# A change to a kernel

A Trainium2 kernel in Tile. Each change is traced through the code before it is run; then its result is given, and at the end why.

## The inputs

From the reference program:

~~~python
kernel_name = 'mk_adj_preln_d4_adj_256_5be0ea'
~~~

The reference program's inputs, by name, type and shape:

~~~text
x: float32 [4096, 256]
adj: int32 [4096, 4096]
L0_gnn_W: float32 [256, 256]
L0_gnn_a: float32 [4, 128]
L1_gnn_W: float32 [256, 256]
L1_gnn_a: float32 [512, 1]
L2_gnn_weights: float32 [4, 256, 64]
L2_gnn_biases: float32 [4, 64]
L2_gnn_phis: float32 [4, 128, 1]
L3_gnn_Wq: float32 [256, 256]
L3_gnn_bq: float32 [256]
L3_gnn_Wk: float32 [256, 256]
L3_gnn_bk: float32 [256]
L3_gnn_Wv: float32 [256, 256]
L3_gnn_bv: float32 [256]
~~~

## The kernel

This version passes the check below. Parts that the changes do not touch are left out, as marked.

~~~python
from contextlib import ExitStack
import concourse.bass as bass
import concourse.tile as tile
from concourse import mybir
from concourse.bass import ts
from concourse.masks import make_identity
from concourse._compat import with_exitstack
F32 = mybir.dt.float32
F16 = mybir.dt.float16
BF16 = mybir.dt.bfloat16
I32 = mybir.dt.int32
AF = mybir.ActivationFunctionType
ALU = mybir.AluOpType
AX = mybir.AxisListType
PSUM = bass.MemoryType.PSUM
DRAM = bass.MemoryType.DRAM
P = 128
D = 256
KC = D // P
IB = 512
SUB = IB // P
JG = 4
EPS = 1e-5
NEG = -(2.0**100)
TO_L3 = 1e4 * 2.0**-100
LAG = 3
U32 = mybir.dt.uint32
F8 = mybir.dt.float8e4
CH = 256
TOPK = 24
CAPS = [
    23, 14, 13, 12, 12, 11, 11, 10, 10, 10, 9, 9, 9, 9, 9, 8,
    8, 8, 8, 7, 7, 7, 7, 6, 6, 6, 6, 5, 5, 5, 4, 3,
]
KEPT = 15
MORE = CAPS[0] - KEPT
MARK = 4096.0
PAIR = D * 8
FAR = -1e30
W = 264
WL = W + TOPK
ORDER = [0, 30] + [b for k in range(1, 15) for b in (k, 30 - k)] + [15, 31]
LATE = [
    (30, 31), (28, 29), (26, 27), (0,), (24, 25), (1,), (2,), (3, 4), (23,), (5, 6), (7, 8),
    (9,), (10, 11), (12, 13), (14,), (15, 16), (17, 18), (19, 20), (21, 22),
]
RING = 36 * 512
AT_ONCE = 8
EARLY = 6
OWN = 2 * D + 12
# ... lines 51 to 56 stand in the diff
        self.ctx, self.tc, self.nc = ctx, tc, tc.nc
        self.x_in, self.adj, self.out = x, adj, out
        self.n = x.shape[0]
        self.nt = self.n // P
    def run(self, w0, a0, w1, a1, w2, b2, phi2, wq, bq, wk, bk, wv, bv):
        tc, nc = self.tc, self.nc
        with ExitStack() as ctx:
            const = self.const = ctx.enter_context(tc.tile_pool(name="s_const", bufs=1))
            self.dram = ctx.enter_context(tc.tile_pool(name="s_dram", bufs=1, space=DRAM))
            self.work = ctx.enter_context(tc.tile_pool(name="s_work", bufs=1))
            nc.scalar.preload_act_table_set("natural_log_exp_and_others")
            E = mybir.EngineType
            with tc.manual_schedule(engines={E.PE, E.DVE, E.Activation, E.SP}):
                self.given = (w1, a1, w2, b2, phi2, wq, bq, wk, bk, wv, bv)
                self.lists(w0, a0)
            return self.layers()
    def constants(self):
        nc, const = self.nc, self.const
        self.ident = const.tile([P, P], F32, name="s_ident")
        make_identity(nc, self.ident)
        self.ident_bf = const.tile([P, P], BF16, name="s_ident_bf")
        nc.vector.tensor_copy(self.ident_bf, self.ident)
        self.mark = const.tile([P, P], BF16, name="s_mark")
        nc.vector.tensor_scalar(self.mark, self.ident, MARK, None, ALU.mult)
        self.below = const.tile([P, P], BF16, name="s_below")
        ones = self.ones = const.tile([P, P], BF16, name="s_ones")
        nc.vector.memset(ones, 1.0)
        nc.vector.memset(self.below, -1.0)
        nc.gpsimd.affine_select(
            out=self.below, in_=self.below, pattern=[[-1, P]], compare_op=ALU.is_ge, fill=0.0,
            base=0, channel_multiplier=1,
        )
        self.eps = const.tile([P, 1], F32, name="s_eps")
        nc.vector.memset(self.eps, EPS)
        self.over = self.const.tile([P, 1], F32, name="s_over_mark")
        nc.vector.memset(self.over, -MARK)
        self.none = self.const.tile([P, 1], F32, name="s_none_n")
        nc.vector.memset(self.none, float(n))
    def load_w(self, name, w):
        w_sb = self.const.tile([P, KC, D], F32, name=f"s_w_{name}")
        if len(w.shape) == 3:
            for c in range(KC):
                self.nc.sync.dma_start(
                    out=w_sb[:, c, :].rearrange("p (h f) -> p h f", h=4),
                    in_=w[:, ts(c, P), :].rearrange("h p f -> p h f"),
                )
        else:
            self.nc.sync.dma_start(out=w_sb, in_=w.rearrange("(c p) f -> p c f", p=P))
        return w_sb
    def extended(self, name, w, a, H, bias=None):
        nc, const = self.nc, self.const
        per = D // H
        we = const.tile([P, KC, W], F32, name=f"s_we_{name}")
        nc.gpsimd.memset(we[:, :, D:W], 0.0)
        if len(w.shape) == 3:
            for c in range(KC):
                nc.sync.dma_start(
                    out=we[:, c, 0:D].rearrange("p (h f) -> p h f", h=4),
                    in_=w[:, ts(c, P), :].rearrange("h p f -> p h f"),
                )
        else:
            nc.sync.dma_start(out=we[:, :, 0:D], in_=w.rearrange("(c p) f -> p c f", p=P))
        ab = self.work.tile([P, 2, H, per], F32, name=f"s_a_{name}", tag="ab", bufs=2)
        for k in range(2):
            nc.sync.dma_start(
                out=ab[:, k], in_=a[:, k * per : (k + 1) * per].partition_broadcast(P)
            )
        be = None
        rows = [(we[:, c, :]) for c in range(KC)]
        if bias is not None:
            be = const.tile([P, W], F32, name=f"s_be_{name}")
            nc.sync.dma_start(
                out=be[:, 0:D].rearrange("p (h f) -> p h f", h=4), in_=bias.partition_broadcast(P)
            )
            rows.append(be)
        yield
        for i, r in enumerate(rows):
            if i and H == 4:
                yield
            for k, at in ((1, D), (0, D + H)):
# ... lines 137 to 141 left out
        yield we, be
    def weights(self):
# ... lines 144 to 146 left out
        next(second)
        third = self.extended("l2", w2, phi2, 4, bias=b2)
        next(third)
# ... lines 150 to 159 left out
        yield
        self.we1, _ = next(second)
        *_, (self.we2, self.be2) = third
        nc.scalar.activation(self.wq, self.wq, AF.Copy, scale=0.125)
        nc.scalar.activation(self.bqkv[:, 0:D], self.bqkv[:, 0:D], AF.Copy, scale=0.125)
        yield
# ... lines 166 to 173 left out
        both = self.pool.tile([P, 2, EARLY, W], F32, name="s_none", tag="g", bufs=4)
        both = both.rearrange("p u k w -> p (u k w)")
# ... lines 176 to 185 left out
    def lists(self, w0, a0):
        tc, nc, nt, n = self.tc, self.nc, self.nt, self.n
        self.ok = self.const.tile([P, 8], F32, name="s_ok")
        nc.vector.memset(self.ok, 1.0)
        with ExitStack() as ctx:
# ... lines 191 to 196 left out
            self.sums = self.pool.tile([P, nt, 4], F32, name="s_sums", bufs=1)
# ... lines 198 to 200 left out
    def scan(self, w0, a0):
        nc, nt, n = self.nc, self.nt, self.n
# ... lines 203 to 206 left out
        def load(upto):
            while state["load"] < min(upto, 4 * nt):
# ... lines 209 to 212 left out
        def cast(upto):
            while state["cast"] < min(upto, 4 * nt):
# ... lines 215 to 218 left out
                nc.scalar.activation(
                    low[r][:, quarter(q)], raw.pop(q), AF.Copy, saturate=False,
                    accum_out=self.sums[:, r, h : h + 1],
# ... lines 222 to 239 left out
        def stats(g):
            norms[g] = self.norms_of(self.pool, xl(g), 4, f"t{g}")
            for k in range(4):
                next(norms[g])
        def roots(g):
            next(norms[g])
        def scaled(g):
            scale[g] = next(norms[g])
        bring(0)
        first = self.extended("l0", w0, a0, 4)
        next(first)
# ... lines 251 to 266 left out
        def run(engine, at):
            for work in todo[engine].pop(at, ()):
                work()
        def table(u):
# ... lines 271 to 282 left out
            yield
# ... lines 284 to 286 left out
            yield
# ... lines 288 to 299 left out
            yield
        made = {}
        def tick(k):
            if k < 2 * groups:
                made[k] = table(k)
            for u in (k, k - 1, k - 2):
                if u in made:
                    next(made[u])
# ... lines 308 to 314 left out
        for j in range(nt // 2):
            plan("act", 8 * j + 8, lambda j=j: self.number(j))
            stages = self.early(j)
            step = lambda stages=stages: next(stages)
# ... lines 319 to 326 left out
        plan("pe", steps + 1, lambda: next(sorting))
        plan("dve", steps + 2, lambda: next(sorting))
# ... lines 329 to 331 left out
        def mark(at):
# ... lines 333 to 338 left out
            if g == 3:
                self.merge(r, cand.pop(r))
# ... lines 341 to 350 left out
        for at in range(8, end + 1):
            if at == steps - 16:
                next(later)
# ... lines 354 to 369 left out
        next(later)
        self.checks()
    def constants(self):
        nc, const, pool = self.nc, self.const, self.pool
        nt, n = self.nt, self.n
# ... lines 375 to 413 left out
        Q = TOPK + 1
        self.num = pool.tile([P, Q], F32, name="s_num", bufs=1)
        nc.gpsimd.iota(
            self.num, pattern=[[-1, Q]], base=TOPK, channel_multiplier=0,
# ... lines 418 to 428 left out
        nc.gpsimd.affine_select(
            out=self.below, in_=self.below, pattern=[[-1, P]], compare_op=ALU.is_ge, fill=0.0,
# ... lines 431 to 461 left out
    def apart(self, j):
        nc = self.nc
        top = self.top.pop(j)
# ... lines 465 to 484 left out
        nc, nt, n = self.nc, self.nt, self.n
# ... lines 486 to 489 left out
    def early(self, j):
# ... lines 491 to 500 left out
        yield
# ... lines 502 to 516 left out
        yield
        nc.vector.tensor_reduce(tot, p.rearrange("p u k h -> p u h k"), AX.X, ALU.add)
        me = pool.tile([P, 2, D], F32, name=f"s_mee_{j}", tag="mee", bufs=2)
        nc.vector.tensor_tensor(
            me.rearrange("p u (h d) -> p u h d", h=H),
# ... lines 522 to 524 left out
        for u in range(2):
            yield
# ... lines 527 to 530 left out
        yield
        acc = self.pp.tile([P, IB], F32, name=f"s_ae_{j}", tag="ps")
        acc = acc.rearrange("p (u d) -> p u d", u=2)
        nc.tensor.matmul(acc, lhsT=self.ident, rhs=me, start=True, stop=False)
        yield
        for k in range(E):
# ... lines 537 to 539 left out
            yield
        nc.scalar.copy(two[:, :, D : 2 * D], acc)
        yield
    def norms_of(self, pool, x, m, name, minus=None):
        nc = self.nc
        mv = pool.tile([P, m, 2], F32, name=f"s_mv_{name}", tag=f"mv{m}", bufs=2)
        for k in range(m):
# ... lines 547 to 549 left out
            if m > 1:
                yield None
# ... lines 552 to 560 left out
        yield None
# ... lines 562 to 571 left out
        yield rn
    def sort(self):
        nc, nt = self.nc, self.nt
# ... lines 575 to 577 left out
        nc.vector.tensor_reduce(edges, self.sums, AX.X, ALU.add)
# ... lines 579 to 581 left out
        Q = TOPK + 1
# ... lines 583 to 585 left out
        hot = lst.tile([P, Q, nt], BF16, name="s_hot", bufs=1)
        nc.vector.tensor_tensor(
            hot, deg.unsqueeze(1).to_broadcast([P, Q, nt]),
            num.unsqueeze(2).to_broadcast([P, Q, nt]), ALU.is_equal,
        )
        hf = hot.rearrange("p q t -> p (q t)")
        parts = [(a, min(a + IB, Q * nt)) for a in range(0, Q * nt, IB)]
# ... lines 593 to 599 left out
        yield
        run = self.ran = wide("s_run")[:, : Q * nt].rearrange("p (q t) -> p q t", q=Q)
        rf = run.rearrange("p q t -> p (q t)")
        place = wide("s_where")[:, : Q * nt]
        for (a, b), bank in zip(parts, total):
# ... lines 605 to 608 left out
        for (a, b), bank in zip(parts, rank):
# ... lines 610 to 612 left out
        nc.vector.tensor_reduce(posf, place.rearrange("p (q t) -> p t q", q=Q), AX.X, ALU.add)
# ... lines 614 to 616 left out
        yield
# ... lines 618 to 633 left out
        nc, nt, ok, found, lst = self.nc, self.nt, self.ok, self.found, self.pool
# ... lines 635 to 650 left out
        nc, tc, nt, n = self.nc, self.tc, self.nt, self.n
# ... lines 652 to 672 left out
    def own_rows(self, i, after=None):
# ... lines 674 to 685 left out
        nc, nt, n, near = self.nc, self.nt, self.n, self.near
# ... lines 687 to 828 left out
    def normed(self, pool, xt, name):
# ... lines 830 to 844 left out
        yield None
        h = pool.tile([P, D], F32, name=f"s_h_{name}", tag="h", bufs=2)
        act(h, xt, AF.Relu, bias=at, scale=r)
        yield h
    def turned(self, pool, h, name):
# ... lines 850 to 856 left out
        yield None
# ... lines 858 to 861 left out
        yield ht
    def bank(self, name):
        if self.groups is None:
            return self.pp.tile([P, IB], F32, tag="ps", name=name)
        k = self.free.pop(0)
# ... lines 867 to 873 left out
    def writes(self, m):
# ... lines 875 to 879 left out
        for o in self.written:
            if o is not self.latest:
                self.tc.declare_no_dep(m.ins, o, reason="TensorE's own, and read in between")
# ... lines 883 to 897 left out
    def covered(self, g, start, size):
        for a, b, some in self.ever:
            if a < start + size and start < b:
                for o in some:
                    self.tc.declare_no_dep(g, o, reason="its block's last is waited for")
    def behind(self, got, product):
        for f in got:
            self.tc.declare_no_dep(product.ins, f, reason="VectorE's products come in between")
        return product
# ... lines 907 to 927 left out
    def layers(self):
        tc, nc, nt = self.tc, self.nc, self.nt
        with ExitStack() as ctx:
            big = self.big = ctx.enter_context(tc.tile_pool(name="s_big", bufs=1))
# ... lines 932 to 938 left out
            self.rows = [rx[:, b, D : D + W] for b in range(nt)]
# ... lines 940 to 942 left out
            self.ring = big.tile([P, RING], F32, name="s_ring")
# ... lines 944 to 970 left out
    def late(self):
        nc, pool, nt, H = self.nc, self.pool, self.nt, 4
        slots = RING // W
        ring = self.ring[:, : slots * W].rearrange("p (k w) -> p k w", w=W)
        todo, held, at, past, got = list(range(len(LATE))), {}, 0, self.past, {}
        exps, sums, behind, turning, rows = {}, {}, {}, {}, {}
# ... lines 977 to 994 left out
        def deliver():
            while pending:
                b = pending.pop(0)
# ... lines 998 to 1001 left out
                self.tc.declare_no_dep(s, group="rows", reason="places differ")
                self.tc.add_to_no_dep_group("rows", s)
                self.told.append(s)
        def fill(i):
            nonlocal at
            deliver()
            while todo and todo[0] <= i + 4:
                m, K = size(todo[0])
                s = (at if at + m * K <= slots else 0) if K else 0
                if any(s < e and b < s + m * K for b, e in held.values()):
                    return
                j = todo.pop(0)
                low, high = s * W, (s + m * K) * W
                ends = [e for a, b, e in past if a < high and low < b]
                past[:] = [(a, b, e) for a, b, e in past if not (a < high and low < b)]
                for u, b in enumerate(LATE[j]):
                    for k in range(K):
                        last[j] = g = take(
                            ring[:, s + u * K + k, :], self.tab[0],
                            self.near[:, b, EARLY + k : EARLY + k + 1],
                        )
                        got.setdefault(j, []).append(g)
                        if u == k == 0:
                            for _, end in ends:
                                self.tc.add_manual_dep(
                                    g, end.name,
                                    mybir.DependencyInfo(
                                        mybir.DependencyClass.Sync, mybir.DependencyReason.DATA
                                    ),
                                    reason="the group's slots are free",
                                )
                        self.covered(g, (s + u * K + k) * W, W)
                last.setdefault(j, last.get(j - 1))
                if j + 2 < len(LATE) and j > 2:
                    self.own_rows(j + 2, last[j - 1])
                held[j] = (s, s + m * K)
                at = s + m * K if K else at
        def gathered(i):
            m, K = size(i)
            return ring[:, held[i][0] : held[i][1], :].rearrange("p (n k) w -> p n k w", n=m)
        def scores(i):
            m, K = size(i)
            if K == 0:
                return
            e = pool.tile([P, 2 * 9 * H], F32, name=f"s_e_0_{i}", tag="e0", bufs=3)
            flat = e[:, : m * (K + 1) * H]
            e = flat.rearrange("p (n k h) -> p n k h", n=m, h=H)
            most, src = part(i, 2 * D, 2 * D + H), part(i, 2 * D + H, 2 * D + 2 * H)
            near = e[:, :, :K, :]
            nc.vector.tensor_tensor(
                near, gathered(i)[:, :, :, D : D + H],
                src.unsqueeze(2).to_broadcast([P, m, K, H]), ALU.add,
            )
            nc.vector.scalar_tensor_tensor(near, near, 0.2, near, ALU.mult, ALU.max)
            nc.scalar.copy(e[:, :, K, :], most)
            by_head = e.rearrange("p n k h -> p n h k")
            top = pool.tile([P, 2, H], F32, name=f"s_m_0_{i}", tag="m0", bufs=3)[:, :m, :]
            nc.vector.tensor_reduce(top, by_head, AX.X, ALU.max)
            nc.vector.tensor_tensor(
                by_head, by_head, top.unsqueeze(3).to_broadcast([P, m, H, K + 1]), ALU.subtract
            )
            p = self.shares[:, ts(self.turns % 2, TOPK * H)][:, : m * (K + 1) * H]
            self.turns += 1
            nc.scalar.activation(p, flat, AF.Exp)
            exps[i] = p.rearrange("p (n k h) -> p n k h", n=m, h=H)
        def weigh(i):
# ... lines 1068 to 1070 left out
            me = pool.tile([P, 2, D], F32, name=f"s_me_0_{i}", tag="me0", bufs=4)[:, :m, :]
# ... lines 1072 to 1074 left out
            else:
                p = exps.pop(i)
# ... lines 1077 to 1086 left out
            nc.vector.tensor_tensor(
                by_heads(me), by_heads(early),
                share.unsqueeze(3).to_broadcast([P, m, H, D // H]), ALU.mult,
            )
            if K == 0:
                sums[i] = me
                return
            acc = self.pacc.tile([P, 2, D], F32, tag="acc", name=f"s_acc_0_{i}")[:, :m, :]
            nc.tensor.matmul(acc, lhsT=self.ident, rhs=me, start=True, stop=False)
            g, some = gathered(i), []
            for u in range(m):
                for k0 in range(0, K, AT_ONCE):
# ... lines 1099 to 1105 left out
                    self.covered(scaled.ins, (held[i][0] + u * K + k0) * W, (k1 - k0) * W)
# ... lines 1107 to 1112 left out
            sums[i] = acc
            start, end = held[i]
            past.append((start * W, end * W, (some[:-1], some[-1])))
            self.ever.append((start * W, end * W, some[:-1]))
        def settle(i):
            m, _ = size(i)
            xt, acc = part(i, 0, D), sums.pop(i)
# ... lines 1120 to 1122 left out
            yield
            nc.vector.scalar_tensor_tensor(ex, ex, 0.0, xt, ALU.min, ALU.add)
            nc.vector.scalar_tensor_tensor(xt, acc, 0.0, ex, ALU.max, ALU.add)
            norm = self.norms_of(pool, xt if m > 1 else xt[:, 0, :], m, f"0_{i}", self.minus)
            for _ in range(m if m > 1 else 0):
                next(norm)
            next(norm)
            yield
            rn = next(norm)
# ... lines 1132 to 1141 left out
            yield
# ... lines 1143 to 1147 left out
            yield
# ... lines 1149 to 1154 left out
            yield
        steps = {}
        def go_on(i):
            if 0 <= i < len(LATE):
                if i not in steps:
                    steps[i] = settle(i)
                next(steps[i])
        for i in range(len(LATE) + 3):
            fill(i)
# ... lines 1164 to 1167 left out
            if i < len(LATE):
                scores(i)
# ... lines 1170 to 1173 left out
            if i < len(LATE):
                weigh(i)
                del held[i]
            go_on(i - 1)
        deliver()
    def layer(self, l):
        nc, nt, vs = self.nc, self.nt, {}
        wide = (W, WL, W, 2 * D)[l]
        slots = RING // wide
        ring = self.ring[:, : slots * wide].rearrange("p (k w) -> p k w", w=wide)
        todo, held, at = list(ORDER), {}, 0
# ... lines 1185 to 1187 left out
        def next_in_line(i):
            nonlocal last
# ... lines 1190 to 1193 left out
        def fill(i):
            nonlocal at
            while todo and nt - len(todo) <= i + AHEAD:
# ... lines 1197 to 1201 left out
                if any(s < e and b < s + room for b, e in held.values()) or (
                    l == 3 and len(held) > 3
                ):
                    return
                todo.pop(0)
                if l == 3:
                    vs[j] = self.pool.tile([P, D], F32, name=f"s_vself_{j}", tag="vself", bufs=5)
                    nc.sync.dma_start(out=vs[j], in_=self.tab[3][ts(j, P), D:])
                ends = [
                    e for a, b, e in past if a < (s + room) * wide and s * wide < b
                ]
                past[:] = [
                    (a, b, e) for a, b, e in past if not (a < (s + room) * wide and s * wide < b)
                ]
                for k in range(K):
                    at_k = self.near[:, j, k : k + 1]
                    g = self.fetch(ring[:, s + k, :], self.tab[l], at_k).ins
                    next_in_line(g)
                    self.got.setdefault((l, j), []).append(g)
                    if k == 0:
                        for _, last in ends:
                            self.tc.add_manual_dep(
                                g, last.name,
                                mybir.DependencyInfo(
                                    mybir.DependencyClass.Sync, mybir.DependencyReason.DATA
                                ),
                                reason="the block's slots are free",
                            )
                    self.covered(g, (s + k) * wide, wide)
                    for told in self.told:
                        self.tc.add_manual_dep(
                            g, told.name,
                            mybir.DependencyInfo(
                                mybir.DependencyClass.Sync, mybir.DependencyReason.DATA
                            ),
                            reason="every row",
                        )
                    self.told = []
                if more:
                    g = self.fetch(ring[:, s + KEPT, :], self.tab[l], self.far).ins
                    next_in_line(g)
                    self.got[l, j].append(g)
                    self.covered(g, (s + KEPT) * wide, wide)
                held[j] = (s, s + room)
                self.base[j] = s * wide
                at = s + room if K else at
        sums, behind, turning, flipped, rows = {}, {}, {}, {}, {}
        self.spot, signals, when = None, {}, {}
        def told_by(i, others, step):
            if step in signals:
                for o in others:
                    self.tc.declare_no_dep(i, o, reason="the step's last sum stands behind it")
                self.tc.add_manual_dep(
                    i, signals[step].name,
                    mybir.DependencyInfo(
                        mybir.DependencyClass.Sync, mybir.DependencyReason.DATA
                    ),
                    reason="the step's last sum stands behind what is read",
                )
        def settle(c):
            behind[c] = self.settle(l, c, sums.pop(c), made)
            for _ in range(2):
                next(behind[c])
        def room(k):
            if len(self.free) < k:
                upto("flip", done["norm"] - 1)
                upto("third", done["product"] - 1)
        def norm(d):
            if l < 3:
                room(1)
                turning[d] = self.turned(self.pool, next(behind.pop(d)), f"{l + 1}_{d}")
                next(turning[d])
                when["turn", d] = now, self.wrote
        def flip(d):
            if d in turning:
                flipped[d] = next(turning.pop(d))
                step, wrote = when["turn", d]
                if step < now:
                    told_by(self.read_by, wrote, step)
        def product(d):
            if l < 3:
                spot = self.spot is not None and self.owed.get(self.spot[1]) == 1
                room(1 if l == 1 or spot else 2)
                if d not in flipped:
                    upto("flip", done["product"])
                self.wrote = []
                rows[d] = self.advance(l + 1, d, flipped.pop(d), made)
                next(rows[d])
                when["row", d] = now, self.wrote
        def third(d):
# ... lines 1292 to 1298 stand in the diff
            while made and (len(made) > 1 or todo == []):
                i = self.send(*made.pop(0)).ins
# ... lines 1301 to 1353 stand in the diff
        G = self.slots(l, b)
        K = CAPS[b]
        more = b == 0
        e = pool.tile([P, TOPK, H], F32, name=f"s_e_{l}_{b}", tag="e", bufs=3)
        ek = e[:, : K + 1, :].rearrange("p k h -> p (k h)")
        if l < 3:
            src = mine[:, D + H : D + 2 * H]
            if l == 1:
                nc.scalar.activation(e[:, :G, 0], g[:, :G, D], AF.Identity, bias=src)
                nc.scalar.activation(e[:, K, :], mine[:, D : D + H], AF.Identity, bias=src)
            else:
                first = nc.vector.tensor_tensor(e[:, K, :], mine[:, D : D + H], src, ALU.add)
                nc.vector.tensor_tensor(
                    e[:, :G, :], g[:, :G, D : D + H],
                    src.unsqueeze(1).to_broadcast([P, G, H]), ALU.add,
                )
            if l == 1:
                self.mutual(b, g)
                nc.scalar.copy(self.near[:, b, 0:G], g[:, :G, WL - 1])
            if more:
                self.more_scores(l, mine, g[:, KEPT, :], e)
            slope = 0.01 if l == 1 else 0.2
            steep = nc.vector.scalar_tensor_tensor(ek, ek, slope, ek, ALU.mult, ALU.max)
            if l == 2:
                self.tc.declare_no_dep(steep.ins, first.ins, reason="another sum comes after it")
        else:
            q = self.shares[:, IB - D :]
            nc.scalar.copy(q, mine[:, 0:D])
            nc.scalar.copy(e[:, K, :], self.eself[:, b, :])
            for k0 in range(0, G, AT_ONCE):
                m = min(AT_ONCE, G - k0)
                kq = g[:, k0 : k0 + m, 0:D]
                scaled = nc.vector.tensor_tensor(
                    kq, kq, q.unsqueeze(1).to_broadcast([P, m, D]), ALU.mult
                )
                self.covered(scaled.ins, self.base[b] + k0 * self.wide, m * self.wide)
                nc.vector.tensor_reduce(
                    e[:, k0 : k0 + m, :], kq.rearrange("p k (h d) -> p k h d", h=4), AX.X, ALU.add
                )
            nc.vector.tensor_tensor(
                e[:, :G, :], e[:, :G, :],
                self.away[:, b, :G].unsqueeze(2).to_broadcast([P, G, 4]), ALU.add,
            )
            if more:
                self.more_scores(l, mine, g[:, KEPT, :], e)
        by_head = e[:, : K + 1, :].rearrange("p k h -> p h k")
        top = pool.tile([P, H], F32, name=f"s_m_{l}_{b}", tag="m", bufs=3)
        p = self.shares[:, ts(self.turns % 2, TOPK * H)].rearrange("p (k h) -> p k h", h=H)
        if l == 1:
            nc.vector.tensor_reduce(top, by_head, AX.X, ALU.max, negate=True)
            tot = pool.tile([P, H], F32, name=f"s_t_{l}_{b}", tag="t", bufs=3)
            nc.scalar.activation(ek, ek, AF.Exp, bias=top, accum_out=tot)
            return e, p, tot
        nc.vector.tensor_reduce(top, by_head, AX.X, ALU.max)
        nc.vector.tensor_tensor(
            by_head, by_head, top.unsqueeze(2).to_broadcast([P, H, K + 1]), ALU.subtract
        )
        nc.scalar.activation(p[:, : K + 1, :].rearrange("p k h -> p (k h)"), ek, AF.Exp)
        return p, p, None
    def mutual(self, b, g):
        nc, pool = self.nc, self.pool
        K = self.slots(1, b)
        eq = pool.tile([P, CAPS[0], TOPK - 1], BF16, name=f"s_eq_{b}", tag="eq", bufs=1)
        nc.vector.tensor_scalar(
            eq[:, :K, :], g[:, :K, W : WL - 1], self.own_f[:, b : b + 1], None, ALU.is_equal
        )
        self.seen.append(
            nc.vector.tensor_reduce(self.has[:, b, :K], eq[:, :K, :], AX.X, ALU.max).ins
        )
    def weigh(self, l, b, me, g, made):
        nc, pool = self.nc, self.pool
        H = 1 if l == 1 else 4
        G = self.slots(l, b)
        K = CAPS[b]
        more = b == 0
        exps, p, tot = made
        whole = lambda v: v[:, : K + 1, :].rearrange("p k h -> p h k")
        if tot is None:
            tot = pool.tile([P, H], F32, name=f"s_t_{l}_{b}", tag="t", bufs=3)
            nc.vector.tensor_reduce(tot, whole(p), AX.X, ALU.add)
# ... lines 1434 to 1444 left out
        mev = pool.tile([P, D], F32, name=f"s_me_{l}_{b}", tag="me", bufs=3)
        own = nc.vector.tensor_tensor(
            mev.rearrange("p (h d) -> p h d", h=H), me.rearrange("p (h d) -> p h d", h=H),
            p[:, K, :].unsqueeze(2).to_broadcast([P, H, D // H]), ALU.mult,
        )
        if more:
            rows = self.more_rows(l, p, g[:, KEPT, :])
            some.append(
                self.behind(self.got[l, b], nc.tensor.matmul(
                    acc[:, 0, :], lhsT=self.to_row, rhs=rows, start=False, stop=False
                )).ins
            )
        step = 2 if b in ORDER[-2:] else AT_ONCE
        for k0 in range(0, G, step):
            m = min(step, G - k0)
            v = g[:, k0 : k0 + m, v0 : v0 + D].rearrange("p k (h d) -> p k h d", h=H)
            scaled = nc.vector.tensor_tensor(
                v, v, p[:, k0 : k0 + m, :].unsqueeze(3).to_broadcast([P, m, H, D // H]), ALU.mult
            )
            self.covered(scaled.ins, self.base[b] + k0 * self.wide, m * self.wide)
            k = k0
            while k < k0 + m:
                n = min(2, k0 + m - k) if some else 1
                some.append(
                    self.behind(self.got.get((l, b), ()), nc.tensor.matmul(
                        acc[:, 0:n, :], lhsT=self.ident, rhs=g[:, k : k + n, v0 : v0 + D],
                        start=False, stop=False,
                    )).ins
                )
                k += n
        last = nc.tensor.matmul(
            acc[:, 0, :], lhsT=self.ident, rhs=mev, start=False, stop=True
        ).ins
        self.tc.declare_no_dep(last, own.ins, reason="the slots' products come after it")
        self.read = (some, last)
        return acc
    def settle(self, l, b, acc, made):
        nc, pool = self.nc, self.pool
        xt = self.x[b]
        yield None
        if l == 3:
            tag = ("out", "kv")[ORDER.index(b) % 2]
            wide_as = 2 * D if tag == "kv" else D
            y = pool.tile([P, wide_as], F32, name=f"s_out_{b}", tag=tag, bufs=3)[:, 0:D]
            nc.vector.tensor_reduce(y, acc.rearrange("p u d -> p d u"), AX.X, ALU.add)
            made.append((self.out, self.own(b), y))
            yield None
            return
        s = nc.vector.tensor_reduce(xt, acc.rearrange("p u d -> p d u"), AX.X, ALU.add)
        self.tc.declare_no_dep(
            s.ins, self.took_x.pop(b).ins, reason="the sum's last product comes after it"
        )
        yield from self.normed(pool, xt, f"{l + 1}_{b}")
    def advance(self, l, b, ht, made):
        nc, pool = self.nc, self.pool
        xt = self.x[b]
        name = f"{l}_{b}"
        mine = self.rows[b]
        if l == 2:
            short = b in ORDER[-2:]
            ps = self.times(ht, self.we2, W, name, None if short else self.be2)
            of_row = self.lent
            yield
            self.give(of_row)
            if short:
                i = nc.vector.tensor_tensor(mine, ps, self.be2, ALU.add)
            else:
                i = nc.scalar.copy(mine, ps)
            self.reads.append(i.ins)
            nc.sync.dma_start(out=self.tab[2][ts(b, P), :], in_=mine)
        else:
            ps = self.times(ht, self.wkv, 2 * D, f"kv{name}")
            of_kv = self.lent
            spot, self.spot = self.spot, None
            if spot is not None and self.owed.get(spot[1]) == 1:
                of_q, spot = spot[1], spot[0]
                self.owed[of_q] += 1
                ps_q = self.times(ht, self.wq, D, f"q{name}", None, spot)
            else:
                ps_q = self.times(ht, self.wq, D, f"q{name}")
                of_q = self.lent
            yield
            self.give(of_kv)
            self.give(of_q)
            kv = pool.tile([P, 2 * D], F32, name=f"s_kv_{b}", tag="kv", bufs=3)
            i = nc.vector.tensor_tensor(kv, ps, self.bqkv[:, D:], ALU.add)
            self.reads.append(i.ins)
            nc.sync.dma_start(out=self.tab[3][ts(b, P), :], in_=kv)
# ... lines 1533 to 1538 stand in the diff
                kv[:, 0:D].rearrange("p (h d) -> p h d", h=4), ALU.mult,
            )
            nc.vector.tensor_reduce(self.eself[:, b, :], qk, AX.X, ALU.add)
            for k, v in ((0, q), (1, kv[:, 0:D])):
                junk = pool.tile([P, D], F32, name=f"s_sq_{b}_{k}", tag="sq", bufs=1)
                nc.scalar.activation(
                    junk, v, AF.Square, accum_out=self.norms[:, k, b : b + 1]
                )
    def symmetric(self):
        nc, ok = self.nc, self.ok[:, 4:5]
        all_of = nc.vector.scalar_tensor_tensor(
            self.has, self.away[:, :, : CAPS[0]], 1.0 / FAR, self.has, ALU.mult, ALU.max
        )
        for i in self.seen[:-1]:
            self.tc.declare_no_dep(all_of.ins, i, reason="the last of them is waited for")
        nc.vector.tensor_reduce(self.both[:, 0:1], self.has, AX.XY, ALU.min)
        nc.vector.tensor_reduce(ok, self.both, AX.X, ALU.min)
        nc.vector.tensor_scalar(ok, ok, 0.5, None, ALU.is_ge)
    def verdict(self):
        nc, pool, ok = self.nc, self.work, self.ok
        nm = pool.tile([P, 2], F32, name="s_nm")
        nc.vector.tensor_reduce(nm, self.norms, AX.X, ALU.max)
        low = pool.tile([P, 1], F32, name="s_okmin")
        nc.vector.tensor_reduce(low, ok, AX.X, ALU.min)
        tr = self.bank("s_tr")
        for k, v in enumerate((nm[:, 0:1], nm[:, 1:2], low)):
            nc.tensor.transpose(tr[0:1, ts(k, P)], v, self.ident)
        r = pool.tile([1, 4], F32, name="s_r")
        nc.vector.tensor_reduce(
            r[:, 0:2], tr[0:1, : 2 * P].rearrange("o (k p) -> o k p", k=2), AX.X, ALU.max
        )
        nc.vector.tensor_reduce(r[:, 2:3], tr[0:1, 2 * P : 3 * P], AX.X, ALU.min)
        nc.vector.tensor_tensor(r[:, 0:1], r[:, 0:1], r[:, 1:2], ALU.mult)
        nc.vector.tensor_scalar(r[:, 0:1], r[:, 0:1], BOUND * BOUND, None, ALU.is_le)
        nc.vector.tensor_tensor(r[:, 0:1], r[:, 0:1], r[:, 2:3], ALU.mult)
        bad = pool.tile([1, 1], I32, name="s_bad")
        nc.vector.tensor_scalar(bad, r[:, 0:1], -1.0, 1.0, ALU.mult, ALU.add)
        return nc.values_load(bad[0:1, 0:1], min_val=0, max_val=1)
class Net:
    def __init__(self, ctx, tc, x, adj, out):
        self.tc, self.nc, self.out = tc, tc.nc, out
        nc = self.nc
        self.n = x.shape[0]
        self.nt = self.n // P
        self.nb = self.n // IB
        const = ctx.enter_context(tc.tile_pool(name="const", bufs=1))
        self.const = const
        self.big = ctx.enter_context(tc.tile_pool(name="big", bufs=1))
        self.dram = ctx.enter_context(tc.tile_pool(name="dram", bufs=1, space=DRAM))
        self.pacc = ctx.enter_context(tc.tile_pool(name="pacc", bufs=4, space=PSUM))
        self.pp = ctx.enter_context(tc.tile_pool(name="pp", bufs=4, space=PSUM))
        self.ident = const.tile([P, P], F32, name="ident")
        make_identity(nc, self.ident)
        self.ident_bf = const.tile([P, P], BF16, name="ident_bf")
        nc.vector.tensor_copy(self.ident_bf, self.ident)
        self.ident_h = const.tile([P, P], F16, name="ident_h")
        nc.vector.tensor_copy(self.ident_h, self.ident)
        self.off_diag = const.tile([P, P], BF16, name="off_diag")
        nc.vector.tensor_scalar(self.off_diag, self.ident, -1.0, 1.0, ALU.mult, ALU.add)
        self.sel = const.tile([8, 8, P], F32, name="sel")
        nc.vector.tensor_copy(
            self.sel, self.ident[:8, :8].unsqueeze(2).to_broadcast([8, 8, P])
        )
        self.x = self.big.tile([P, self.nt, D], F32, name="x_sb")
        for b in range(self.nb):
            nc.sync.dma_start(
                out=self.x[:, ts(b, SUB), :],
                in_=x[ts(b, IB), :].rearrange("(t p) d -> p t d", p=P),
            )
        self.mask = self.dram.tile([self.n, self.n], BF16, name="mask_d")
        self.mask_t = self.dram.tile([self.n, self.n], BF16, name="mask_t_d")
        self.load_masks(adj)
    def psum(self, name):
        return self.pp.tile([P, IB], F32, tag="ps", name=name)
    def load_masks(self, adj):
        nc, tc = self.nc, self.tc
        per = 8
        with tc.tile_pool(name="mload", bufs=2) as pool:
            for b in range(self.nb):
                cols = pool.tile([P, self.nt, IB], BF16, name=f"mcols_{b}", tag="mcols")
# ... lines 1619 to 1638 left out
        nc, nt = self.nc, self.nt
# ... lines 1640 to 1680 left out
    def rows(self, pool, cols, b, k, name):
# ... lines 1682 to 1685 left out
        r = pool.tile([8, IB], F32, name=f"row_{name}_{b}", tag="rows", bufs=2)
# ... lines 1687 to 1726 left out
    def graph_attention(self, name, w, a, heads, slope, bias=None, elu=False, loops=False):
        nc, tc, nt, n = self.nc, self.tc, self.nt, self.n
        H = heads
        per = D // H
        with ExitStack() as ctx:
# ... lines 1732 to 1741 left out
            with tc.tile_pool(name=f"max_{name}", bufs=1) as mp:
                drow = mp.tile([P, H, n], F32, name=f"drow_{name}")
                with tc.tile_pool(name=f"prep_{name}", bufs=1) as pool:
                    w_sb = pool.tile([P, KC, D], F32, name=f"w_{name}")
                    if H == 4 and len(w.shape) == 3:
# ... lines 1747 to 1762 left out
                    for g in range(self.nb):
# ... lines 1764 to 1789 left out
                        r = self.rows(pool, dst, g, H, f"d{name}")
# ... lines 1791 to 1818 left out
            for b in range(self.nb):
                r = self.rows(pool, ab, b, 2 * H, f"ab{name}")
# ... lines 1821 to 1878 left out
    def dot_attention(self, wq, bq, wk, bk, wv, bv):
        nc, tc, nt, n, nb = self.nc, self.tc, self.nt, self.n, self.nb
        scale = 1.0 / 8.0
        with ExitStack() as ctx:
# ... lines 1883 to 1961 left out
            for b in range(nb):
                q = heads_of(b)
                r = self.rows(pool, neg_max, b, 4, "nm")
# ... lines 1965 to 1972 left out
                def weigh():
                    j, h, p = waiting.pop(0)
                    nc.tensor.matmul(
                        acc[h][:65, :], lhsT=v4[:, j, h, :], rhs=p,
                        start=(j == 0), stop=(j == nt - 1),
                    )
                for j0 in range(0, nt, JG):
# ... lines 1980 to 1988 left out
                    for j in range(j0, j0 + JG):
                        for h in range(4):
# ... lines 1991 to 2003 left out
                            if len(waiting) > LAG:
                                weigh()
                while waiting:
                    weigh()
# ... lines 2008 to 2030 left out
def kernel(**inputs):
# ... lines 2032 to 2038 left out
    for name in _INS:
        a = _np.ascontiguousarray(inputs[name])
        arrays[f"in_{name}_dram"] = a
        args.append(
            nc.dram_tensor(
                f"in_{name}_dram", a.shape, _mybir.dt.from_np(a.dtype), kind="ExternalInput"
            ).ap()
        )
    args.append(
        nc.dram_tensor(
            "out_0_dram", inputs["x"].shape, _mybir.dt.float32, kind="ExternalOutput"
# ... lines 2050 to 2055 left out
~~~

## The check

Each version is built for the chip and then run in the instruction-level simulator with its race detector on. The run must end, and the outputs must be finite and agree with the reference within bounds. A version can fail by a data race, a semaphore race, a deadlock, NaN or inf, wrong values, a read of memory that it has not written, or a refusal by the build. The simulator fills memory that was never written with NaN and refuses most reads of bytes that still belong to an earlier tile. Tile gives a tile its slot at its first write; tiles of one tag take their slots in the order in which the code first writes them, while other ready work may be reordered; a deadlock over slots is found when the kernel is built.

## Change 1, to the kernel above

~~~diff
--- before.py
+++ after.py
@@ -51,6 +51,8 @@
 ROW = OWN + TOPK + 4
 RAW = 6
 AHEAD = 4
+SHORT = 4
+LAGS = [(1, 2, 2), (1, 2, 3), (1, 2, 3), (1, 2, 4), (1, 3, 4), (2, 3, 5)]
 BOUND = 4900.0
 class Sparse:
     def __init__(self, ctx, tc, x, adj, out):
@@ -1292,7 +1294,7 @@
             if l < 3:
                 step, wrote = when["row", d]
                 self.reads = []
-                next(rows.pop(d), None)
+                next(rows[d], None)
                 if step < now:
                     for i in self.reads:
                         told_by(i, wrote, step)
@@ -1301,53 +1303,89 @@
                 next_in_line(i)
                 self.tc.declare_no_dep(i, group="results", reason="places differ")
                 self.tc.add_to_no_dep_group("results", i)
-        stages = {"settle": settle, "norm": norm, "flip": flip, "product": product, "third": third}
+        def rest(d):
+            next(rows.pop(d), None)
+        stages = {
+            "settle": settle, "norm": norm, "flip": flip, "product": product, "third": third,
+            "rest": rest,
+        }
         done = {name: 0 for name in stages}
         def upto(name, k):
             while done[name] <= k:
                 stages[name](ORDER[done[name]])
                 done[name] += 1
-        for i in range(nt):
-            now = i
-            left = nt - 1 - i
-            if l == 3:
-                S = 1 if left < 3 else 2
-                N = F = Q = S + 1
-                T = N
-            else:
-                S = 1 if left < 5 else 2
-                N = 2 if left < 4 else 3
-                Q = 2 if left < 2 else 3 if left < 4 else 4 if left < 6 else 5
-                F, T = max(N, Q - 1), Q + 1
-            fill(i)
-            if (l, i) == (2, 4):
-                self.symmetric()
+        block = lambda i: ring[:, held[ORDER[i]][0] : held[ORDER[i]][1], :]
+        scored = {}
+        def score(i):
             b = ORDER[i]
-            upto("norm", i - N)
-            upto("product", i - Q)
-            g = ring[:, held[b][0] : held[b][1], :]
-            p = self.scores(l, b, self.rows[b], g)
-            if l == 3:
-                upto("third", i - T)
-            sums[b] = self.weigh(l, b, vs.pop(b) if l == 3 else self.rows[b][:, 0:D], g, p)
+            scored[i] = self.scores(l, b, self.rows[b], block(i))
+        now = 0
+        def weigh(i):
+            nonlocal now
+            b = ORDER[i]
+            me = vs.pop(b) if l == 3 else self.rows[b][:, 0:D]
+            sums[b] = self.weigh(l, b, me, block(i), scored.pop(i))
             start, end = held.pop(b)
             past.append((start * wide, end * wide, self.read))
             self.ever.append((start * wide, end * wide, self.read[0]))
             if l < 3:
-                signals[i] = self.read[1]
-            upto("settle", i - S)
-            if l < 3:
+                signals[i], now = self.read[1], i + 1
+        def shape(i):
+            upto("norm", i)
+            upto("flip", i)
+            upto("product", i)
+        for i in range(nt):
+            left = nt - 1 - i
+            fill(i)
+            if (l, i) == (2, 4):
+                self.symmetric()
+            if l == 3:
+                S = 1 if left < 3 else 2
+                score(i)
+                upto("third", i - S - 1)
+                weigh(i)
+                upto("settle", i - S)
+            elif left >= SHORT:
+                S, N, Q = LAGS[min(left - SHORT, len(LAGS) - 1)]
+                F, T = max(N, Q - 1), Q + 1
+                upto("norm", i - N)
+                upto("product", i - Q)
+                score(i)
+                weigh(i)
+                upto("settle", i - S)
                 upto("flip", i - F)
                 upto("third", i - T)
-        now = nt
-        upto("norm", nt - 2)
-        upto("third", nt - 3)
-        upto("product", nt - 2)
-        upto("settle", nt - 1)
-        upto("norm", nt - 1)
-        upto("third", nt - 2)
-        upto("product", nt - 1)
-        upto("third", nt - 1)
+                upto("rest", i - T)
+            elif left > 0:
+                upto("norm", i - 2)
+                upto("product", i - 2)
+                score(i)
+                upto("settle", i - 1)
+                upto("flip", done["norm"] - 1)
+                weigh(i)
+                shape(i - 1)
+                upto("third", i - 2)
+                if left > 1:
+                    upto("settle", i)
+                    upto("norm", i)
+                upto("rest", i - 3)
+            else:
+                score(i)
+                upto("settle", i - 1)
+                weigh(i)
+                upto("third", i - 2)
+                upto("rest", i - 3)
+                shape(i - 1)
+                upto("settle", i)
+                upto("norm", i)
+                upto("third", i - 1)
+                shape(i)
+                upto("third", i)
+                upto("rest", i)
+        if l == 3:
+            upto("third", nt - 3)
+            upto("settle", nt - 1)
+            upto("third", nt - 1)
     def scores(self, l, b, mine, g):
         nc, pool = self.nc, self.pool
         H = 1 if l == 1 else 4
@@ -1533,6 +1571,7 @@
             q = mine[:, 0:D]
             i = nc.vector.tensor_tensor(q, ps_q, self.bqkv[:, 0:D], ALU.add)
             self.reads.append(i.ins)
+            yield
             qk = pool.tile([P, 4, 64], F32, name=f"s_qk_{b}", tag="qk", bufs=2)
             nc.vector.tensor_tensor(
                 qk, q.rearrange("p (h d) -> p h d", h=4),
~~~

### Trace

1. Hunks in order.
 - Constants `SHORT` and `LAGS` are added; no memory is touched.
 - `third` uses `next(rows[d], None)` in place of `rows.pop(d)`.
 - A new stage `rest` pops and finishes the generator. The main loop of `layer` is rewritten as `score`, `weigh`, `shape` and a table of lags, and `now` becomes i+1 after `weigh(i)`. This moves uses of the PSUM banks from `self.free`, the `acc` banks, the tags "kv", "h" and the turned tiles, and the `signals` entries.
 - `advance` gains one `yield` after the q add, so qk, `eself` and the two squares run later. They read tag "kv" (3 buffers) and `self.rows[b]`.

2. Names. `now = 0` stands in `layer` before `def weigh`, so `nonlocal now` binds, and `norm`, `flip`, `product` and `third` read the same cell. `block(i)` looks up `held[ORDER[i]]` when called. In `weigh` it is evaluated as an argument before `start, end = held.pop(b)`. `scored.pop(i)` follows `score(i)` in every branch. `LAGS[min(left - SHORT, 5)]` covers left from 4 upward.

3. Is each stage fed? For l = 1 and 2, i ≤ 22 gives (S,N,Q) = (2,3,5), so F = 4 and T = 6. The trip is norm(i-3), product(i-5), score, weigh, settle(i-2), flip(i-4), third(i-6), rest(i-6), which is the old order with `rest` directly behind `third`. At i=22: norm 19, product 17, settle 20, flip 18, third and rest 16.
 - i=23 (1,3,4): norm 20, product 18-19, settle 21-22, flip to 20, third and rest 17-18.
 - i=24 (1,2,4): norm 21-22, product 20, settle 23, flip 21, third and rest 19.
 - i=25 (1,2,3): norm 23, product 21-22, settle 24, flip to 23, third and rest 20-21.
 - i=26 (1,2,3): norm 24, product 23, settle 25, flip 24, third and rest 22.
 - i=27 (1,2,2): norm 25, product 24-25, settle 26, third and rest 23-24.

 Every norm index was settled, and every flip index normed, so `if d in turning` never skips a block.

4. The tail.
 - i=28: norm 26, product 26, score, settle 27, weigh 28, shape(27), third 25-26, settle 28, norm 28, rest 25.
 - i=29: score, flip 28, weigh 29, shape(28), third 27, settle 29, norm 29, rest 26.
 - i=30: score, flip 29, weigh 30, shape(29), third 28, rest 27.
 - i=31: score, settle 30, weigh 31, third 29, rest 28, shape(30), settle 31, norm 31, third 30, shape(31), third 31, rest 29-31.

 All counters end at 32. `sums` for 28 exists when settle(28) runs, because it follows weigh(28).

5. Does "kv" deadlock? Tile d takes the slot of d-3, whose last readers stand in rest(d-3). third(26) needs rest 23 (done at i=27), and third(28) at i=30 needs rest 25 (i=28). third(29) needs rest 26 (i=29), third(30) needs rest 27 (i=30), and third(31) needs rest 28, which is written earlier in the same trip. At the end 29, 30 and 31 hold exactly three slots.

 `room` can pull `third` forward to `done["product"] - 1`. In norm(29) at i=29 that is third(28), needing rest 25. In product(25) at i=27 it is third(24), needing rest 21, done at i=25. Every required release is written before the new write, so this is no cycle.

6. Are the late reads still valid? The rest reads `q`, which is `mine[:, 0:D]`, and `kv`. Layer 2 last reads row b in `weigh(b)`, before third(b) writes it, and nothing in layer 2 writes row b again. For l=2 the rest of all blocks precedes layer 3, which first reads `self.eself` in its `scores`. For l=1, `advance(2)` ends inside `third`, and `next(rows.pop(d), None)` returns None.

7. Does the new `now` break the replaced waits? `told_by` drops the direct edges to `wrote` and waits for `signals[step]`. With now = k, a turn or product is written after weigh(k-1) and before weigh(k). The branch is taken only for step < now, hence after weigh(k) filled `signals[k]`.

 At i=22 flip 18, whose turn got step 21 in trip 21, sees now = 23 and waits for the last matmul of weigh 21, written after the turn. In the tail product 27 has step 29, and third 27 runs with now = 30 behind `signals[29]`. The Trainium skill's tensor engine page says that MATMULs start and complete in program order, so that wait covers the turn and the product. Flip 28 at i=29 runs before weigh 29, so step 29 is not below now 29 and the ordinary edges stay.

 Both `self.reads.append` lines precede the new yield, so `third` still handles both PSUM reads.

8. Can a wait on `signals` close a cycle? Flip 18 waits for weigh 21, whose VectorE products were written before the flip. Data edges point backwards in the written order.

9. PSUM banks. `room(k)` flushes flips and thirds when `self.free` is short, and `give` stands after both kinds of read are reached, before the new yield. Could `room(1)` leave too few when the spot belongs to d's own turn? Then flip(d) gives that bank back before `advance`, which tests `self.owed.get(spot[1]) == 1` again and finds at least two banks. The number of banks, and the buffers of the turned tile, are in left-out lines.

 The heaviest burst is i=24: 20 flipped, product 19 unread, norm 21 and 22, then product 20. The old loop at i=28 had the same state: 24 flipped, product 23 unread, norm 25 and 26, then product 24. The peak is therefore not new.

 Accumulators settle no later than before: at most three are open.

10. Settled but not normed blocks number at most two (21 and 22 at i=23). The old loop had 25 and 26 pending at i=27. Tag "h" is written and then transposed within one `norm` call, so two buffers suffice.

11. Layer 3: S is 2, then 1. third(i-S-1) stands between score and weigh, and settle(i-S) after weigh, as before with T = S+1. The old norm, flip and product stages do nothing there. The end runs third 29, settle 31, third 30-31, so all results are sent once `todo` is empty. `signals` is not used in layer 3.

12. Weighing. No operand changes engine, shape or memory; only order changes. The riskiest new access is the late read of `kv` in the tail, closed by `upto("rest", i - 3)` written ahead of third(30) and third(31). Next comes the moved `now`, closed by `signals[i], now = self.read[1], i + 1`. What remains open is the hidden bank bookkeeping, whose peak load looks unchanged. The forecast is that the version passes.

Verdict before the run: it passes the check (chance of passing: 82 in 100).

### Result

The version passed the check. It also gave the right result on a Trainium2 chip.

## Why change 1 passed

A near version failed with a data race:

~~~text
PsumBankConflict: PSUM bank conflict (core 0): Activation READ(s_bank_1_4982) and the earlier PE WRITE(s_bank_1_4982) both use PSUM bank 4, partitions 0-31, and nothing orders them: the earlier instruction is PE instruction #1654 and engine Activation is only synchronized with PE instructions through #1649.
Prior Instruction I-7286 :  PE Matmult out=[dt.float32@s_bank_1_4982_set+128:[[512, 128], [1, 128]]] in=[dt.float32@s_ident_83_set:[[128, 128], [1, 128]], dt.float32@s_h_2_14_7282_set+128:[[256, 128], [1, 128]]] start_tensor_calc=True stop_tensor_calc=True is_transpose=True tile_size=(128, 128) tile_position=(0, 0) 
[cut]
~~~

From that version to this one:

~~~diff
--- before.py
+++ after.py
@@ -1320,5 +1320,7 @@
             b = ORDER[i]
             scored[i] = self.scores(l, b, self.rows[b], block(i))
+        now = 0
         def weigh(i):
+            nonlocal now
             b = ORDER[i]
             me = vs.pop(b) if l == 3 else self.rows[b][:, 0:D]
@@ -1328,5 +1330,5 @@
             self.ever.append((start * wide, end * wide, self.read[0]))
             if l < 3:
-                signals[i] = self.read[1]
+                signals[i], now = self.read[1], i + 1
         def shape(i):
             upto("norm", i)
@@ -1334,5 +1336,4 @@
             upto("product", i)
         for i in range(nt):
-            now = i
             left = nt - 1 - i
             fill(i)
@@ -1383,5 +1384,4 @@
                 upto("rest", i)
         if l == 3:
-            now = nt
             upto("third", nt - 3)
             upto("settle", nt - 1)
~~~

What could most easily break is `told_by`. It drops the edges to the writes in `others` and waits for `signals[step]` alone, so that product must come after those writes on the tensor engine. The Trainium skill's tensor engine page says MATMULs complete in program order.

`signals[i], now = self.read[1], i + 1` keeps this true. A turn written after `weigh(28)` gets step 29. In trip 29 `upto("flip", done["norm"] - 1)` comes before `weigh(29)`, so `step < now` is false and the ordinary edges stay.

The near version had `now = i` at the head of the trip. Block 14 is `ORDER[28]`, and in trip 28 `upto("norm", i)` writes its turn after `weigh(28)`, with step 28. In trip 29 its flip saw 28 < 29, dropped the edge to the turn and waited for `signals[28]`, which stands before it.

The message fits. The unordered write is PE instruction #1654, a transpose of `s_h_2_14_7282`, and Activation is synchronized only through #1649. The message does not name #1649. In the written order turn 27, product 27 and the first transpose of turn 28 stand between the last product of `weigh(28)` and #1654, so #1649 likely belongs to block 27, whose flip in trip 28 kept its ordinary edges. Either way it stands before #1654.

The rule about the signal comes from the code, the bank conflict from the message. In the old loop every turn and product stood before its trip's weigh, so `now = i` was safe there.

The trace in hindsight. The forecast was right, and step 7 decided it: its flip 28 in trip 29 is the near version's failing access.

Step 9 is false in "The heaviest burst is i=24". Setting `room` aside, trip 25 holds products 20, 21 and 22 unread beside turn 23. The old trip 28 held 23, 24 and 25 beside turn 26, so its "The peak is therefore not new" stands.

Step 11 is false in "The end runs third 29": trip 31 has S = 1 and already runs third 29, so that closing call does nothing.

Step 9 is also false in "`give` stands after both kinds of read are reached": `self.give(of_kv)` and `self.give(of_q)` stand directly before the two reads. No yield stands between them and the reads, so no other stage is written in between. Step 9 rests on left-out bank code, with "at least two banks" a guess. The pass settles that doubt for the simulator, and the chip run gave the right result.

To carry over. When stages are moved past the instruction that stands in for dropped dependencies, check for each moved write that the recorded step names a signal issued after that write, and that the reader cannot take the shortcut earlier.
